# A change to a kernel

A Trainium2 kernel in raw Bass. Each change is traced through the code before it is run; then its result is given, and at the end why.

## The inputs

From the reference program:

~~~python
kernel_name = 'mk_gnn_resnorm_d4_gnn_r8_1d918b'
~~~

The reference program's inputs, by name, type and shape:

~~~text
x: float32 [12500, 64]
src: int32 [200000]
dst: int32 [200000]
edge_attr_32: float32 [200000, 32]
edge_type_16: int32 [200000]
L0_gnn_W1: float32 [64, 256]
L0_gnn_b1: float32 [256]
L0_gnn_W2: float32 [256, 64]
L0_gnn_b2: float32 [64]
L1_gnn_mW1: float32 [160, 128]
L1_gnn_mb1: float32 [128]
L1_gnn_mW2: float32 [128, 64]
L1_gnn_mb2: float32 [64]
L1_gnn_uW1: float32 [128, 128]
L1_gnn_ub1: float32 [128]
L1_gnn_uW2: float32 [128, 64]
L1_gnn_ub2: float32 [64]
L2_gnn_Wl1: float32 [64, 128]
L2_gnn_Wr1: float32 [64, 128]
L2_gnn_b1: float32 [128]
L2_gnn_gamma1: float32 [128]
L2_gnn_beta1: float32 [128]
L2_gnn_Wl2: float32 [128, 64]
L2_gnn_Wr2: float32 [128, 64]
L2_gnn_b2: float32 [64]
L3_gnn_weight: float32 [16, 64, 64]
~~~

## The kernel

This version passes the check below. Parts that the changes do not touch are left out, as marked.

~~~python
from contextlib import ExitStack
import concourse.bass as bass
from concourse import mybir
from concourse.alu_op_type import AluOpType as ALU
F32 = mybir.dt.float32
I32 = mybir.dt.int32
I16 = mybir.dt.int16
ACT = mybir.ActivationFunctionType
AX = mybir.AxisListType
N = 12500
E = 200000
D = 64
H = 128
DE = 32
R = 16
P = 128
GROUP = 8
SUPER = GROUP * P
SLOTS = 4
SUPERS = -(-E // (SUPER * SLOTS)) * SLOTS
TURNS = SUPERS // SLOTS
CHUNKS = SUPERS * GROUP
UNIT = 250
HALF = UNIT // 2
UNITS = N // UNIT
WIN = P - DE
NPAD = N + P + 44
LAYERS = 5
LN_EPS = 1e-5
BN_EPS = 1e-5
NORM_FLOOR_SQ = 1e-24
RMAX = bass.bass_isa.ReduceOp.max
SPANS_READY, TABLES_READY, PREP_READY = 6, 43, 45
ROWS_OUT = 4 * 16
CHAIN = [6, 4, 4, 12, 4]
def gnn_kernel(nc, x, xT, src_c, dst_c, dst_r, type_c, efT, W1, b1, W2, b2, mW1, mb1, mW2T, mb2,
               uW1, ub1, uW2, ub2, Wl1, Wr1, sb1, gamma, beta, Wl2, Wr2, sb2, Wrel, out):
    ctx = ExitStack()
    with ctx:
        def sb(name, shape, dt=F32):
            return ctx.enter_context(nc.sbuf_tensor(name, shape, dt))
        def sem(name):
            return ctx.enter_context(nc.semaphore(name))
        def dram(name, shape, dt=F32):
            return nc.dram_tensor(name, shape, dt, kind="Internal").ap()
# ... lines 46 to 48 left out
        h_tab = dram("h_tab", [N, D])
        rel_tab = dram("rel_tab", [N * R, D])
        dst_rows = dram("dst_rows", [1, (SUPERS + 2) * SUPER], I16)
        X = sb("X", [P, 2 * UNITS, D + 1])
        AGG = sb("AGG", [P, NPAD])
        HT = sb("HT", [P, N])
        INV = sb("INV", [P, 2 * UNITS])
        SRC = sb("SRC", [P, CHUNKS + SLOTS * GROUP], I32)
        IDX3 = sb("IDX3", [P, CHUNKS + SLOTS * GROUP], I32)
        DREL = sb("DREL", [P, SUPERS + 1, GROUP])
        FIRST = sb("FIRST", [P, SUPERS + 2])
        FIRSTP = sb("FIRSTP", [P, SUPERS + 2])
        FIRST_I = sb("FIRST_I", [1, SUPERS + 2], I32)
        WINS_I = sb("WINS_I", [1, SUPERS + 2], I32)
        DONE_I = sb("DONE_I", [1, TURNS + 1], I32)
        FRONT_I = sb("FRONT_I", [1, TURNS], I32)
        IDXB = sb("IDXB", [P, SLOTS, GROUP], I32)
        G = sb("G", [P, SLOTS, GROUP, P])
        OH = sb("OH", [P, 2, GROUP, WIN])
        DCUR = sb("DCUR", [P, GROUP])
        FCUR = sb("FCUR", [P, 1])
        TICK = sb("TICK", [1, SLOTS])
        MIXT = HT[:, 0:2 * SUPER].rearrange("p (b e) -> p b e", b=2)
        o = 2 * SUPER
        MIXW = HT[:, o:o + 2 * H].rearrange("p (b n) -> p b n", b=2)
        o += 2 * H
        MOREW = HT[0:WIN, o:o + H]
        o += H
        HID = HT[:, o:o + 2 * SUPER].rearrange("p (b e) -> p b e", b=2)
        o += 2 * SUPER
        DROW = HT[0:WIN, o:o + SUPER].bitcast(I16).rearrange("p (b e) -> p b e", b=2)
        o += SUPER
        DI = HT[:, o:o + CHUNKS].bitcast(I32)
        o += CHUNKS
        DF = HT[:, o:o + CHUNKS]
        o += CHUNKS
        T1 = HT[:, o:o + CHUNKS].bitcast(I32)
        o += CHUNKS
        DST16 = HT[:, o:o + CHUNKS // 2].bitcast(I16)
        FA = sb("FA", [1, 2, SUPERS])
        IOTA = sb("IOTA", [P, P])
        PIOTA = sb("PIOTA", [P, 1])
        IDENT = sb("IDENT", [P, P])
        ONES = sb("ONES", [P, HALF])
        ZERO = sb("ZERO", [P, UNIT])
# ... lines 94 to 97 left out
        b2r, ub2r, sb2r = rows[:, 0:D], rows[:, D:2 * D], rows[:, 2 * D:3 * D]
# ... lines 99 to 112 left out
        wl2 = sb("wl2", [P, D])
        wr2 = sb("wr2", [P, D])
        wrel = sb("wrel", [D, R * D])
        Z = sb("Z", [P, UNIT])
        XU = sb("XU", [P, 2, D + 1])
        IU = sb("IU", [P, 2])
        XT = sb("XT", [D + 1, UNIT])
        POS = sb("POS", [P, 2 * UNIT])
        NEG = sb("NEG", [P, 2 * UNIT])
        HB = POS[:, :].rearrange("p (b n) -> p b n", b=2)
        Y = sb("Y", [P, 2, H])
        Y2 = sb("Y2", [P, 2, H])
        XS = sb("XS", [P, 2, D])
        ST6 = sb("ST6", [P, 2, 6])
        MV = sb("MV", [P, 2, 2])
        SS = sb("SS", [P, 2])
        VE = sb("VE", [P, 2])
        SQ = sb("SQ", [P, 2])
        RS = sb("RS", [P, 2])
        STG = sb("STG", [P, 2, R * D])
        MM = STG[:, 0, 0:2 * SUPERS]
        MR = STG[:, 1, 0:2 * SUPERS]
        BST = sb("BST", [P, UNITS, 6])
        BMV = sb("BMV", [P, 2])
        BT = sb("BT", [P, 4])
        BSC = sb("BSC", [P, 1])
        BSH = sb("BSH", [P, 1])
        def pb(name, shape):
            return ctx.enter_context(nc.psum_tensor(name, shape, F32))
        PH = [pb("PH0", [P, SUPER]), pb("PH1", [P, SUPER])]
        PAG = [pb("PAG0", [P, 512]), pb("PAG1", [P, 512])]
        NA = pb("NA", [P, 512])
        NB = pb("NB", [P, 512])
        PT = NB[:, 256:256 + UNIT]
        x_in = sem("x_in")
        src_in = sem("src_in")
        loaded = sem("loaded")
        agg_zero = sem("agg_zero")
        zero_ready = sem("zero_ready")
        const_pool = sem("const_pool")
        prep = sem("prep")
        spans_out = sem("spans_out")
        rows_out = sem("rows_out")
        products = sem("products")
        idx_staged = [sem(f"idx_staged{h}") for h in range(SLOTS)]
        gathered = [sem(f"gathered{h}") for h in range(SLOTS)]
        released = sem("released")
# ... lines 160 to 162 left out
        pool_go, act_go, dve_go = sem("pool_go"), sem("act_go"), sem("dve_go")
# ... lines 164 to 193 left out
        bn_hot = sem("bn_hot")
        bn_map = sem("bn_map")
        bn_out = sem("bn_out")
        bn_stored = [sem("bn_stored0"), sem("bn_stored1")]
        l3_hot, l3_products, l3_scaled = sem("l3_hot"), sem("l3_products"), sem("l3_scaled")
# ... lines 199 to 210 left out
        ALL_LOADED = 16 * (len(early) + 1)
        block = ctx.enter_context(nc.Block())
        def rows_of(tab, u):
            return tab[bass.ds(u * UNIT, UNIT), :].rearrange("(a p) c -> p a c", p=HALF)
        def within(at):
            return nc.s_assert_within(at, 0, N)
        def unit_of_turn(eng, i):
            return [eng.value_load(DONE_I[0:1, bass.ds(i + k, 1)], min_val=0, max_val=UNITS) for k in range(2)]
        def stage_of_turn(eng, turn_units, node, h):
            lo, hi = turn_units
            with eng.If(hi > lo):
                node(nc.s_assert_within(lo, 0, UNITS - 1), h)
        def last_units(eng, node):
            lo = eng.value_load(DONE_I[0:1, TURNS:TURNS + 1], min_val=0, max_val=UNITS)
            with eng.Fori(lo, UNITS) as u:
                for h in range(SLOTS):
                    node(nc.s_assert_within(u, 0, UNITS - 1), h)
        STORE = [32, 16, 0, 16, 16]
        def all_stored(p):
            return STORE[p] * (UNITS + 1)
        def slot_gathered(p, i):
            return i * (16 * GROUP) + 16 * GROUP * (TURNS * p + 1)
        @block.sync
        def _(sp):
            sp.dma_start(SRC[:, 0:CHUNKS], src_c).then_inc(src_in, 16)
            sp.dma_start(DI, dst_c).then_inc(x_in, 16)
            sp.dma_start(T1, dst_r).then_inc(x_in, 16)
            for tile, array in early:
                sp.dma_start(tile, array).then_inc(loaded, 16)
            sp.wait_ge(agg_zero, 1)
            sp.dma_start(AGG[0:D, 0:N], xT).then_inc(loaded, 16)
            sp.wait_ge(zero_ready, 1)
            sp.dma_start(near_tab[N:N + P, :], ZERO[:, 0:H]).then_inc(rows_out, 16)
            sp.dma_start(near_tab[N + P:NPAD, :], ZERO[0:NPAD - N - P, 0:H]).then_inc(rows_out, 16)
            sp.wait_ge(prep, 1)
            sp.dma_start(dst_rows[0, 0:SUPERS * SUPER].rearrange("(p c) -> p c", p=P), DST16).then_inc(rows_out, 16)
            sp.dma_start(dst_rows[0, SUPERS * SUPER:].rearrange("(p c) -> p c", p=P),
                         ZERO[:, 0:GROUP].bitcast(I16)).then_inc(rows_out, 16)
            def stream(s, b):
                w0 = sp.value_load(FIRST_I[0:1, bass.ds(s, 1)], min_val=0, max_val=N)
                sp.dma_start(MIXT[WIN:P, b, :], efT[:, bass.ds(s * SUPER, SUPER)]).then_inc(ef_in[b], 16)
                sp.dma_start(DROW[:, b, :], dst_rows[:, bass.ds(s * SUPER, SUPER)].to_broadcast([WIN, SUPER]))\
                  .then_inc(ef_in[b], 16)
                sp.dma_start(MIXW[0:WIN, b, :], near_tab[bass.ds(w0, WIN), :]).then_inc(ef_in[b], 16)
                n = sp.value_load(WINS_I[0:1, bass.ds(s, 1)], min_val=1, max_val=P + 4)
                with sp.If(n > 1):
                    with sp.Fori(1, n) as it:
                        sp.reg_add(more, more, 1)
                        sp.wait_ge(more_done, sp.snap(more))
                        sp.dma_start(MOREW, near_tab[bass.ds(within(w0 + it * WIN), WIN), :])\
                          .then_inc(more_in, 16)
                    sp.wait_ge(more_done, sp.snap(sp.snap(more) + 1))
                    sp.sem_inc(sp_go, 1)
            more = sp.alloc_register("sp_more")
            sp.reg_mov(more, 0)
            for p in range(LAYERS):
                numbers = IDX3 if p == 4 else SRC
                if p == 0:
                    sp.wait_ge(const_pool, 4)
                    sp.wait_ge(src_in, 16)
                if p == 4:
                    sp.wait_ge(prep, TABLES_READY)
                for h in range(SLOTS):
                    if p:
                        sp.wait_ge(gathered[h], 16 * GROUP * TURNS * p)
                        sp.wait_ge(idx_staged[h], 16 * (TURNS + 1) * p)
                    sp.dma_start(IDXB[:, h, :], numbers[:, h * GROUP:(h + 1) * GROUP]).then_inc(idx_staged[h], 16)
                if p == 1:
                    sp.wait_ge(rows_out, ROWS_OUT)
                    sp.wait_ge(prep, TABLES_READY)
                    sp.wait_ge(stored[0], all_stored(0))
                    stream(0, 0)
# ... lines 283 to 291 left out
                            sp.sem_inc(sp_go, 1)
                            stream(i * SLOTS + (h + 2), h % 2)
                if p == 2:
                    with sp.Fori(0, UNITS // 2) as i:
                        for b in range(2):
                            sp.wait_ge(bn_out, i * 2 + (b + 3))
                            sp.dma_start(rows_of(h_tab, i * 2 + b),
                                         STG[0:HALF, b, 0:2 * D].rearrange("p (a c) -> p a c", a=2))\
                              .then_inc(bn_stored[b], 16)
            for h in range(SLOTS):
                sp.wait_ge(idx_staged[h], 16 * (TURNS + 1) * LAYERS)
            sp.wait_ge(stored[4], all_stored(4))
        @block.gpsimd
        def _(pool):
            nc.gpsimd.iota(IOTA[:, :], [[1, P]], base=0, channel_multiplier=0,
                           allow_small_or_imprecise_dtypes=True).then_inc(const_pool, 1)
            nc.gpsimd.iota(PIOTA[:, :], [[0, 1]], base=0, channel_multiplier=1,
                           allow_small_or_imprecise_dtypes=True).then_inc(const_pool, 1)
            nc.gpsimd.memset(SRC[:, CHUNKS:], 0).then_inc(const_pool, 1)
            nc.gpsimd.memset(IDX3[:, CHUNKS:], 0).then_inc(const_pool, 1)
            pool.wait_ge(prep, SPANS_READY)
            nc.gpsimd.partition_all_reduce(MR, MM, P, RMAX).then_inc(spans_out, 1)
            tabs = [x, far_tab, x2_tab, h_tab, rel_tab]
            for p in range(LAYERS):
                if p == 0:
                    pool.wait_ge(const_pool, 4)
                if p == 1:
                    pool.wait_ge(stored[0], all_stored(0))
                if p == 2:
                    pool.wait_ge(stored[1], all_stored(1))
                if p == 3:
                    for b in range(2):
                        pool.wait_ge(bn_stored[b], 16 * (UNITS // 2))
                if p == 4:
                    pool.wait_ge(stored[3], all_stored(3))
                w = tabs[p].shape[1]
                with pool.Fori(0, TURNS) as i:
                    for h in range(SLOTS):
                        pool.wait_ge(idx_staged[h], i * 16 + 16 * ((TURNS + 1) * p + 1))
                        pool.wait_ge(released, i * SLOTS + (SUPERS * p + h + 1))
                        pool.sem_inc(pool_go, 1)
                        for j in range(GROUP):
                            pool.indirect_dma_start(
                                out=G[:, h, j, 0:w], out_offset=None, in_=tabs[p],
                                in_offset=bass.IndirectOffsetOnAxis(ap=IDXB[:, h, j:j + 1], axis=0),
                            ).then_inc(gathered[h], 16)
        @block.scalar
        def _(act):
            def root(p, u, n=1, k=0):
                act.wait_ge(var_ready[p], u * n + (k + 1))
                nc.scalar.activation(SQ[0:HALF, :], VE[0:HALF, :], ACT.Sqrt).then_inc(root_ready[p], 1)
            def flip_copy(p, u):
                m = D + 1 if p == 1 else D
                act.wait_ge(flipped[p], u + 1)
                nc.scalar.activation(XT[0:m, :], PT[0:m, :], ACT.Copy).then_inc(flip_copied[p], 1)
            def tile_free(p, u):
                act.wait_ge(stored[p], u * STORE[p] + STORE[p])
                act.sem_inc(act_go, 1)
# ... lines 350 to 379 left out
            def node2(u, stage):
# ... lines 381 to 389 left out
                if stage == 3:
                    act.wait_ge(l2_flipped, u + 1)
                    act.sem_inc(act_go, 1)
                    nc.scalar.activation(HT[:, bass.ds(u * UNIT, UNIT)], NA[:, 0:UNIT], ACT.Copy).then_inc(l2_kept, 1)
            def normalized_hidden(u, b, ready):
                nc.scalar.activation(HB[:, b, :], HT[:, bass.ds(u * UNIT, UNIT)], ACT.Relu,
                                     bias=BSH[:, 0:1], scale=BSC[:, 0:1]).then_inc(ready, 1)
            def batch_norm_table():
                act.wait_ge(bn_var, 1)
                nc.scalar.activation(BT[:, 1:2], BT[:, 0:1], ACT.Sqrt).then_inc(bn_root, 1)
                act.wait_ge(bn_ready, 1)
                act.wait_ge(l2_kept, UNITS)
                act.sem_inc(act_go, 1)
                with act.Fori(0, UNITS // 2) as i:
                    for b in range(2):
                        act.wait_ge(bn_map, i * 2 + (b + 1))
                        act.sem_inc(act_go, 1)
                        normalized_hidden(i * 2 + b, b, bn_hot)
            def node3(u, stage):
                if stage == 0:
                    normalized_hidden(u, 0, l3_hot)
                if stage == 1:
                    act.wait_ge(l3_products, u + 1)
                    for a in range(2):
                        last = nc.scalar.activation(Y2[0:HALF, a, 0:D], NB[0:HALF, a * D:(a + 1) * D], ACT.Copy,
                                                    scale=IU[0:HALF, a:a + 1])
                    last.then_inc(l3_scaled, 1)
                if stage == 2:
                    for k in range(3):
                        root(3, u, 3, k)
                if stage == 3:
                    flip_copy(3, u)
                    tile_free(3, u)
                    for k in range(4):
                        act.wait_ge(l3_map, u * 4 + (k + 1))
                        nc.scalar.activation(STG[0:HALF, k // 2, (k % 2) * 512:(k % 2) * 512 + 512],
                                             (NA, NB)[k % 2][0:HALF, :], ACT.Copy).then_inc(l3_map_copied, 1)
                    act.wait_ge(l3_map_copied, u * 4 + 4)
                    act.dma_start(rows_of(rel_tab.rearrange("(n r) d -> n (r d)", r=R), u), STG[0:HALF, :, :])\
                       .then_inc(stored[3], 16)
            def node4(u, stage):
                if stage == 2:
                    root(4, u)
                if stage == 3:
                    act.wait_ge(x_new[4], u + 1)
                    act.dma_start(rows_of(out, u), XS[0:HALF, :, :]).then_inc(stored[4], 16)
            node = [node0, node1, node2, node3, node4]
            for p in range(LAYERS):
                if STORE[p]:
                    act.sem_inc(stored[p], STORE[p])
            act.wait_ge(loaded, ALL_LOADED)
            act.wait_ge(prep, TABLES_READY)
            act.sem_inc(act_go, 1)
            for p in range(LAYERS):
                if p == 2:
                    act.wait_ge(ef_in[1], 48 * (SUPERS // 2 + 1))
                if p == 3:
                    act.wait_ge(bn_map, UNITS + 2)
                with act.Fori(0, TURNS) as i:
                    turn_units = unit_of_turn(act, i)
                    for h in range(SLOTS):
                        if p == 1:
                            act.wait_ge(mixed, i * SLOTS + (h + 2))
                            nc.scalar.activation(HID[:, h % 2, :], HID[:, h % 2, :], ACT.Relu).then_inc(relu_done, 1)
                        stage_of_turn(act, turn_units, node[p], h)
                last_units(act, node[p])
# ... lines 456 to 458 left out
        def _(dve):
            step = [0]
            def link(ins):
                step[0] += 1
                ins.then_inc(prep, 1)
                dve.wait_ge(prep, step[0])
            nc.vector.memset(ZERO[:, :], 0.0).then_inc(zero_ready, 1)
            nc.vector.memset(AGG[:, :], 0.0).then_inc(agg_zero, 1)
            nc.vector.memset(ONES[:, :], 1.0)
            nc.vector.memset(rows[:, 3 * D:3 * D + H], 0.0)
            nc.vector.memset(G[:, :, :, D:P], 1.0).then_inc(released, 1)
            dve.sem_inc(released, SLOTS - 1)
            dve.wait_ge(x_in, 32)
            link(nc.vector.tensor_copy(DST16, T1))
            link(nc.vector.tensor_copy(DF, DI))
            DFv = DF.rearrange("p (s j) -> p s j", j=GROUP)
# ... lines 475 to 478 left out
            assert step[0] == SPANS_READY
            dve.wait_ge(spans_out, 1)
            link(nc.vector.memset(WINS_I[:, SUPERS:], 1))
            link(nc.vector.tensor_scalar_mul(FIRST[:, 0:SUPERS], MR[:, SUPERS:], -1.0))
            dve.wait_ge(const_pool, 2)
            link(nc.vector.tensor_scalar(FIRSTP[:, :], FIRST[:, :], PIOTA[:, 0:1], None, ALU.add))
            link(nc.vector.tensor_copy(FIRST_I[:, :], FIRST[0:1, :]))
            link(nc.vector.tensor_tensor(DREL[:, 0:SUPERS, :], DFv,
# ... lines 487 to 504 left out
            link(nc.vector.tensor_scalar(FA[:, 1 - a, 0:TURNS], FA[:, a, 0:TURNS], -(UNIT - 1) / 2, 1.0 / UNIT,
                                         ALU.add, ALU.mult))
            link(nc.vector.tensor_scalar_max(FA[:, a, 0:TURNS], FA[:, 1 - a, 0:TURNS], 0.0))
            link(nc.vector.tensor_copy(FRONT_I[:, 0:TURNS], FA[:, a, 0:TURNS]))
            link(nc.vector.memset(FRONT_I[:, 0:1], 0))
            turn_no = IOTA[0:1, 0:TURNS]
            room = 64
            here = slice(room, room + TURNS)
            link(nc.vector.memset(FA[:, :, :], float(N)))
            link(nc.vector.tensor_tensor(FA[:, 0, here], FRONT_I[:, :], turn_no, ALU.subtract))
            a = 0
            for k in (1, 2, 4, 8, 16, 32):
                link(nc.vector.tensor_tensor(FA[:, 1 - a, here], FA[:, a, here],
                                             FA[:, a, room - k:room - k + TURNS], ALU.min))
                a = 1 - a
            link(nc.vector.tensor_tensor(DONE_I[:, 1:], FA[:, a, here], turn_no, ALU.add))
            link(nc.vector.memset(DONE_I[:, 0:1], 0))
            dve.wait_ge(src_in, 16)
            dve.wait_ge(loaded, ALL_LOADED)
            link(nc.vector.tensor_scalar(DI, SRC[:, 0:CHUNKS], float(R), None, ALU.mult))
# ... lines 525 to 527 left out
            dve.wait_ge(products, 1)
            link(nc.vector.tensor_copy(mu[:, :], NA[:, 0:H]))
            link(nc.vector.tensor_copy(u1[D:D + 1, :], NB[0:1, 0:H]))
            dve.sem_inc(mixed, 1)
            dve.sem_inc(added, 2)
            assert step[0] == PREP_READY, step[0]
            far = dve.alloc_register("dve_far")
# ... lines 535 to 538 left out
            def far_link(ins):
                ins.then_inc(far_step, 1)
                dve.reg_add(steps, steps, 1)
                dve.wait_ge(far_step, dve.snap(steps))
                dve.sem_inc(dve_go, 1)
            def one_hot(b, d):
                return nc.vector.tensor_tensor(OH[:, b, :, :], IOTA[:, 0:WIN].unsqueeze(1).to_broadcast([P, GROUP, WIN]),
                                               d.unsqueeze(2).to_broadcast([P, GROUP, WIN]), ALU.is_equal)
            def targets(s):
                return DREL[:, bass.ds(s, 1), :].rearrange("p a j -> p (a j)")
            def add_window(b, m, at):
                dst = AGG[0:m, bass.ds(at, WIN)]
                return nc.vector.tensor_tensor(dst, dst, PAG[b][0:m, 0:WIN], ALU.add)
# ... lines 552 to 569 left out
            def release(h):
                nc.vector.memset(TICK[:, h:h + 1], 0.0).then_inc(released, 1)
            def hot_T(t, b, uses, first=False):
                dve.wait_ge(ef_in[b], uses * 48)
                if not first:
                    dve.wait_ge(pre_done, t)
                dve.sem_inc(dve_go, 1)
                nc.vector.tensor_scalar(MIXT[0:WIN, b, :], DROW[:, b, :], FIRSTP[0:WIN, bass.ds(t, 1)], None,
                                        ALU.is_equal).then_inc(hotT_ready, 1)
            def more_hot_T(t, b):
                n = dve.value_load(WINS_I[0:1, bass.ds(t, 1)], min_val=1, max_val=P + 4)
                with dve.If(n > 1):
                    dve.wait_ge(pre_done, t + 2)
                    far_link(nc.vector.tensor_scalar(FCUR[:, :], FIRSTP[:, bass.ds(t, 1)], 0.0, None, ALU.add))
                    with dve.Fori(1, n) as it:
                        far_link(nc.vector.tensor_scalar(FCUR[:, :], FCUR[:, :], float(WIN), None, ALU.add))
                        dve.reg_add(more, more, 1)
                        dve.wait_ge(more_done, dve.snap(more))
                        nc.vector.tensor_scalar(MIXT[0:WIN, b, :], DROW[:, b, :], FCUR[0:WIN, 0:1], None,
                                                ALU.is_equal).then_inc(more_hot, 1)
                    dve.wait_ge(more_done, dve.snap(dve.snap(more) + 1))
                    dve.sem_inc(dve_go, 1)
            def move(dst, src_):
                return nc.vector.tensor_scalar(dst, src_, 1.0, None, ALU.mult)
            def steps_of(p, u, before=0):
                count = [before]
                def run(*instructions):
                    count[0] += 1
                    instructions[-1].then_inc(chain[p], 1)
                    dve.wait_ge(chain[p], u * CHAIN[p] + count[0])
                def done():
                    assert count[0] == CHAIN[p], (p, count[0])
                return run, done
            def fetch(p, u, m):
                move(Z[0:m, :], AGG[0:m, bass.ds(u * UNIT, UNIT)])
                if p in (2, 3):
                    move(IU[0:HALF, :], INV[0:HALF, bass.ds(u * 2, 2)])
                last = move(XU[0:HALF, :, :] if p else XU[0:HALF, :, 0:D],
                            X[0:HALF, bass.ds(u * 2, 2), :] if p else X[0:HALF, bass.ds(u * 2, 2), 0:D])
                last.then_inc(staged[p], 1)
                dve.wait_ge(staged[p], u + 1)
                nc.vector.tensor_scalar(AGG[:, bass.ds(u * UNIT, UNIT)], ZERO[:, :], 0.0, None, ALU.add)\
                  .then_inc(cleared[p], 1)
# ... lines 613 to 630 left out
            def inverse_norm(p, u, run, w, n, k):
                y = Y[0:HALF, :, 0:w]
                run(nc.vector.tensor_tensor(Y2[0:HALF, :, 0:w], y, y, ALU.mult))
                run(nc.vector.tensor_reduce(SS[0:HALF, :], Y2[0:HALF, :, 0:w], AX.X, ALU.add))
                nc.vector.tensor_scalar(VE[0:HALF, :], SS[0:HALF, :], NORM_FLOOR_SQ, None, ALU.max)\
                  .then_inc(var_ready[p], 1)
                dve.wait_ge(root_ready[p], u * n + (k + 1))
                run(nc.vector.reciprocal(RS[0:HALF, :], SQ[0:HALF, :]))
            def halves(t, w=D):
                return t.rearrange("p (a c) -> p a c", c=w)
# ... lines 641 to 667 left out
            def node1(u, stage):
                if stage == 0:
                    fetch(1, u, H)
                if stage == 3:
                    run, done = steps_of(1, u)
                    dve.wait_ge(y_ready[1], u + 1)
                    run(nc.vector.tensor_tensor(Y[0:HALF, :, 0:D], halves(NB[0:HALF, 0:2 * D]), XU[0:HALF, :, 0:D],
                                                ALU.add))
                    layer_norm(1, u, run)
                    done()
# ... lines 678 to 696 left out
            def batch_norm_table():
                dve.wait_ge(l2_stats, UNITS)
                nc.vector.bn_aggr(BMV[:, :], BST[:, :, :].rearrange("p u c -> p (u c)")).then_inc(bn_step, 1)
                dve.wait_ge(bn_step, 1)
                nc.vector.tensor_scalar(BT[:, 0:1], BMV[:, 1:2], BN_EPS, None, ALU.add).then_inc(bn_var, 1)
                dve.wait_ge(bn_root, 1)
                nc.vector.reciprocal(BT[:, 2:3], BT[:, 1:2]).then_inc(bn_step, 1)
                dve.wait_ge(bn_step, 2)
                nc.vector.tensor_tensor(BSC[:, :], BT[:, 2:3], gam[:, :], ALU.mult).then_inc(bn_step, 1)
                dve.wait_ge(bn_step, 3)
                nc.vector.tensor_tensor(BT[:, 3:4], BMV[:, 0:1], BSC[:, :], ALU.mult).then_inc(bn_step, 1)
                dve.wait_ge(bn_step, 4)
                nc.vector.tensor_tensor(BSH[:, :], bet[:, :], BT[:, 3:4], ALU.subtract).then_inc(bn_ready, 1)
                def rows_out_of_psum(u, b, first):
                    dve.wait_ge(bn_map, u + 3)
                    if not first:
                        dve.wait_ge(bn_stored[b], (u - b) * 8)
                    move(STG[0:HALF, b, 0:2 * D], (NA, NB)[b][0:HALF, 0:2 * D]).then_inc(bn_out, 1)
                for b in range(2):
                    rows_out_of_psum(b, b, True)
                with dve.Fori(1, UNITS // 2) as i:
                    for b in range(2):
                        rows_out_of_psum(i * 2 + b, b, False)
            def node3(u, stage):
                if stage == 0:
                    fetch(3, u, D)
                if stage == 1:
                    run, done = steps_of(3, u)
                    dve.wait_ge(l3_scaled, u + 1)
                    run(nc.vector.tensor_tensor(Y[0:HALF, :, 0:D], halves(NA[0:HALF, 0:2 * D]), Y2[0:HALF, :, 0:D],
                                                ALU.add))
                    dve.sem_inc(dve_go, 1)
                if stage == 2:
                    run, done = steps_of(3, u, 1)
                    for k in range(2):
                        inverse_norm(3, u, run, D, 3, k)
                        run(*[nc.vector.scalar_tensor_tensor(Y[0:HALF, a_, 0:D], Y[0:HALF, a_, 0:D],
                                                             RS[0:HALF, a_:a_ + 1], XU[0:HALF, a_, 0:D],
                                                             ALU.mult, ALU.add) for a_ in range(2)])
                    layer_norm(3, u, run, 3, 2)
                    done()
            def node4(u, stage):
                if stage == 0:
                    fetch(4, u, D)
                if stage == 2:
                    run, done = steps_of(4, u)
                    dve.wait_ge(y_ready[4], u + 1)
                    run(nc.vector.tensor_tensor(Y[0:HALF, :, 0:D], halves(NB[0:HALF, 0:2 * D]), XU[0:HALF, :, 0:D],
                                                ALU.add))
                    layer_norm(4, u, run)
                    done()
            node = [node0, node1, node2, node3, node4]
            one_hot(0, targets(0)).then_inc(onehot_ready, 1)
            for p in range(LAYERS):
# ... lines 751 to 757 left out
                    hot_T(0, 0, 1, first=True)
                    more_hot_T(0, 0)
                with dve.Fori(0, TURNS) as i:
                    turn_units = unit_of_turn(dve, i)
                    for h in range(SLOTS):
                        if p == 1:
                            hot_T(i * SLOTS + (h + 1), (h + 1) % 2, i * (SLOTS // 2) + ((h + 1) // 2 + 1))
                            dve.wait_ge(pre_done, i * SLOTS + (h + 2))
                            dve.wait_ge(gathered[h], slot_gathered(p, i))
                            nc.vector.tensor_tensor(HID[:, h % 2, :], PH[h % 2][:, :],
                                                    G[:, h, :, :].rearrange("p j c -> p (j c)"), ALU.add)\
# ... lines 769 to 788 left out
        def _(pe):
            def mm(dst, lhsT, rhs, start=True, stop=True):
                return nc.tensor.matmul(dst, lhsT, rhs, start=start, stop=stop, skip_group_check=True)
            def with_bias(dst, lhsT, rhs, bias):
                mm(dst, lhsT, rhs, stop=False)
                return mm(dst, ONES[0:1, 0:HALF], bias, start=False)
            def half(a):
                return slice(a * HALF, (a + 1) * HALF)
# ... lines 797 to 809 left out
            def sum_window(p, h, m):
                msg = HID[:, h % 2, :].rearrange("p (j c) -> p j c", j=GROUP) if p == 1 else G[:, h, :, :]
                for j in range(GROUP):
                    last = mm(PAG[h % 2][0:m, 0:WIN], msg[:, j, 0:m], OH[:, h % 2, j, :], j == 0, j == GROUP - 1)
                return last
# ... lines 815 to 827 left out
            def pre(t, b, uses, first=False):
                n = pe.value_load(WINS_I[0:1, bass.ds(t, 1)], min_val=1, max_val=P + 4)
                pe.wait_ge(ef_in[b], uses * 48)
                pe.wait_ge(hotT_ready, t + 1)
                if not first:
                    pe.wait_ge(mixed, t)
                pe.sem_inc(pe_go, 1)
                for j in range(GROUP):
                    c = slice(j * P, (j + 1) * P)
                    last = mm(PH[b][:, c], MIXT[:, b, c], MIXW[:, b, :], j % 4 == 0, j % 4 == 3)
                last.then_inc(pre_done, 1)
                with pe.If(n > 1):
                    with pe.Fori(1, n) as it:
                        pe.reg_add(more, more, 1)
                        window = pe.snap(more)
                        landed = pe.snap(window * 16)
                        pe.wait_ge(more_in, landed)
                        pe.wait_ge(more_hot, window)
                        for j in range(GROUP):
                            c = slice(j * P, (j + 1) * P)
                            last = mm(PH[b][:, c], MIXT[0:WIN, b, c], MOREW, False, j % 4 == 3)
                        last.then_inc(more_done, 1)
            def flip(p, tile, m):
                for a in range(2):
                    last = mm(PT[0:m, half(a)], tile[0:HALF, a, 0:m], IDENT[0:HALF, 0:HALF])
                last.then_inc(flipped[p], 1)
# ... lines 854 to 903 left out
                        last = mm(NA[:, half(a)], Y2[0:HALF, a, :], IDENT[0:HALF, 0:HALF])
                    last.then_inc(l2_flipped, 1)
            def batch_norm_table():
                with pe.Fori(0, UNITS // 2) as i:
                    for b in range(2):
                        pe.wait_ge(bn_hot, i * 2 + (b + 1))
                        pe.wait_ge(bn_out, i * 2 + (b + 1))
                        for a in range(2):
                            last = mm((NA, NB)[b][0:HALF, a * D:(a + 1) * D], HB[:, b, half(a)], wl2[:, :])
                        last.then_inc(bn_map, 1)
            def node3(u, stage):
                if stage == 1:
                    pe.wait_ge(staged[3], u + 1)
                    pe.wait_ge(l3_hot, u + 1)
                    for a in range(2):
                        mm(NB[0:HALF, a * D:(a + 1) * D], Z[0:D, half(a)], IDENT[0:D, 0:D])
                        last = with_bias(NA[0:HALF, a * D:(a + 1) * D], HB[:, 0, half(a)], wr2[:, :], sb2r)
                    last.then_inc(l3_products, 1)
                if stage == 3:
                    pe.wait_ge(x_new[3], u + 1)
                    flip(3, XS, D)
                    pe.wait_ge(flip_copied[3], u + 1)
                    for k in range(4):
                        if k >= 2:
                            pe.wait_ge(l3_map_copied, u * 4 + (k - 1))
                        mm((NA, NB)[k % 2][0:HALF, :], XT[0:D, half(k // 2)],
                           wrel[:, (k % 2) * 512:(k % 2) * 512 + 512]).then_inc(l3_map, 1)
            def node4(u, stage):
                if stage == 1:
                    pe.wait_ge(staged[4], u + 1)
                    for a in range(2):
                        last = mm(NB[0:HALF, a * D:(a + 1) * D], Z[0:D, half(a)], IDENT[0:D, 0:D])
                    last.then_inc(y_ready[4], 1)
            node = [node0, node1, node2, node3, node4]
            for p in range(LAYERS):
                m = (D + 1, H, D, D, D)[p]
                if p == 1:
                    pre(0, 0, 1, first=True)
                with pe.Fori(0, TURNS) as i:
                    turn_units = unit_of_turn(pe, i)
                    for h in range(SLOTS):
                        n = pe.value_load(WINS_I[0:1, bass.ds(i * SLOTS + h, 1)], min_val=1, max_val=P + 4)
                        if p == 1:
# ... lines 947 to 952 left out
def kernel(x, src, dst, edge_attr_32, edge_type_16, L0_gnn_W1, L0_gnn_b1, L0_gnn_W2, L0_gnn_b2,
# ... lines 954 to 959 left out
    def padded(a, last, fill):
        a = np.asarray(a)
        out = np.full(a.shape[:-1] + (last,), fill, a.dtype)
        out[..., :a.shape[-1]] = a
        return out
    def by_chunk(a, fill):
        return padded(a, CHUNKS * P, fill).reshape(CHUNKS, P).T
    def column(a):
        return np.asarray(a).reshape(-1, 1)
    def row(a):
        return np.asarray(a).reshape(1, -1)
# ... lines 971 to 983 left out
    args = [nc.dram_tensor(f"in_{name}", a.shape, mybir.dt.from_np(a.dtype), kind="ExternalInput").ap()
            for name, a in arrays.items()]
    out = nc.dram_tensor("out", (N, D), F32, kind="ExternalOutput").ap()
# ... lines 987 to 990 left out
~~~

## The check

Each version is built for the chip and then run in the instruction-level simulator with its race detector on. The run must end, and the outputs must be finite and agree with the reference within bounds. A version can fail by a data race, a semaphore race, a deadlock, NaN or inf, wrong values, a read of memory that it has not written, or a refusal by the build. The simulator fills memory that was never written with NaN and refuses most reads of bytes that still belong to an earlier tile. The race detector takes semaphore waits and drains, with what follows from them, as order. Queue order serves between TensorE's matmuls and transposes, except in the row-tile case below; on another engine it does not order a compute instruction's write after an earlier compute instruction's read, whatever the distance. It also counts as data races, when nothing orders them, two engines on one PSUM bank and 32-partition quadrant, reads included; two matmuls from different row tiles of one tiling mode into one bank and quadrant; and two Pool instructions in which different Q7 cores both read or both write the same 16 partitions, the cores being counted from each operand's start partition. A wait on an engine's compute instruction covers its earlier compute instructions. Most reads of SBUF or PSUM bytes last written under another tensor's name are refused, padding included.

## Change 1, to the kernel above

~~~diff
--- before.py
+++ after.py
@@ -25,12 +25,14 @@
 UNITS = N // UNIT
 WIN = P - DE
 NPAD = N + P + 44
+BN_UNITS = 5
+BN_STEPS = UNITS // BN_UNITS
 LAYERS = 5
 LN_EPS = 1e-5
 BN_EPS = 1e-5
 NORM_FLOOR_SQ = 1e-24
 RMAX = bass.bass_isa.ReduceOp.max
-SPANS_READY, TABLES_READY, PREP_READY = 6, 43, 45
+SPANS_READY, TABLES_READY, PREP_READY = 6, 33, 35
 ROWS_OUT = 4 * 16
 CHAIN = [6, 4, 4, 12, 4]
 def gnn_kernel(nc, x, xT, src_c, dst_c, dst_r, type_c, efT, W1, b1, W2, b2, mW1, mb1, mW2T, mb2,
@@ -61,7 +63,6 @@
         FIRST_I = sb("FIRST_I", [1, SUPERS + 2], I32)
         WINS_I = sb("WINS_I", [1, SUPERS + 2], I32)
         DONE_I = sb("DONE_I", [1, TURNS + 1], I32)
-        FRONT_I = sb("FRONT_I", [1, TURNS], I32)
         IDXB = sb("IDXB", [P, SLOTS, GROUP], I32)
         G = sb("G", [P, SLOTS, GROUP, P])
         OH = sb("OH", [P, 2, GROUP, WIN])
@@ -85,6 +86,8 @@
         T1 = HT[:, o:o + CHUNKS].bitcast(I32)
         o += CHUNKS
         DST16 = HT[:, o:o + CHUNKS // 2].bitcast(I16)
+        HBN = G[:, :, :, :].rearrange("p h j c -> p (h j c)")[:, 0:2 * BN_UNITS * UNIT]\
+            .rearrange("p (b n) -> p b n", b=2)
         FA = sb("FA", [1, 2, SUPERS])
         IOTA = sb("IOTA", [P, P])
         PIOTA = sb("PIOTA", [P, 1])
@@ -119,7 +122,7 @@
         XT = sb("XT", [D + 1, UNIT])
         POS = sb("POS", [P, 2 * UNIT])
         NEG = sb("NEG", [P, 2 * UNIT])
-        HB = POS[:, :].rearrange("p (b n) -> p b n", b=2)
+        HB = POS[:, 0:UNIT]
         Y = sb("Y", [P, 2, H])
         Y2 = sb("Y2", [P, 2, H])
         XS = sb("XS", [P, 2, D])
@@ -214,17 +217,23 @@
             return tab[bass.ds(u * UNIT, UNIT), :].rearrange("(a p) c -> p a c", p=HALF)
         def within(at):
             return nc.s_assert_within(at, 0, N)
-        def unit_of_turn(eng, i):
+        def units_of_turn(eng, i):
             return [eng.value_load(DONE_I[0:1, bass.ds(i + k, 1)], min_val=0, max_val=UNITS) for k in range(2)]
         def stage_of_turn(eng, turn_units, node, h):
             lo, hi = turn_units
             with eng.If(hi > lo):
                 node(nc.s_assert_within(lo, 0, UNITS - 1), h)
+                if h == SLOTS - 1:
+                    second = eng.snap(lo + 1)
+                    with eng.If(hi > second):
+                        units(eng, second, hi, node)
+        def units(eng, lo, hi, node):
+            with eng.Fori(lo, hi) as u:
+                for h in range(SLOTS):
+                    node(nc.s_assert_within(u, 0, UNITS - 1), h)
         def last_units(eng, node):
             lo = eng.value_load(DONE_I[0:1, TURNS:TURNS + 1], min_val=0, max_val=UNITS)
-            with eng.Fori(lo, UNITS) as u:
-                for h in range(SLOTS):
-                    node(nc.s_assert_within(u, 0, UNITS - 1), h)
+            units(eng, lo, UNITS, node)
         STORE = [32, 16, 0, 16, 16]
         def all_stored(p):
             return STORE[p] * (UNITS + 1)
@@ -235,9 +244,12 @@
             sp.dma_start(SRC[:, 0:CHUNKS], src_c).then_inc(src_in, 16)
             sp.dma_start(DI, dst_c).then_inc(x_in, 16)
             sp.dma_start(T1, dst_r).then_inc(x_in, 16)
+            sp.wait_ge(const_pool, 2)
+            sp.wait_ge(src_in, 16)
+            for h in range(SLOTS):
+                sp.dma_start(IDXB[:, h, :], SRC[:, h * GROUP:(h + 1) * GROUP]).then_inc(idx_staged[h], 16)
             for tile, array in early:
                 sp.dma_start(tile, array).then_inc(loaded, 16)
-            sp.wait_ge(agg_zero, 1)
             sp.dma_start(AGG[0:D, 0:N], xT).then_inc(loaded, 16)
             sp.wait_ge(zero_ready, 1)
             sp.dma_start(near_tab[N:N + P, :], ZERO[:, 0:H]).then_inc(rows_out, 16)
@@ -265,15 +277,11 @@
             sp.reg_mov(more, 0)
             for p in range(LAYERS):
                 numbers = IDX3 if p == 4 else SRC
-                if p == 0:
-                    sp.wait_ge(const_pool, 4)
-                    sp.wait_ge(src_in, 16)
                 if p == 4:
                     sp.wait_ge(prep, TABLES_READY)
-                for h in range(SLOTS):
-                    if p:
-                        sp.wait_ge(gathered[h], 16 * GROUP * TURNS * p)
-                        sp.wait_ge(idx_staged[h], 16 * (TURNS + 1) * p)
+                for h in range(SLOTS if p else 0):
+                    sp.wait_ge(gathered[h], 16 * GROUP * TURNS * p)
+                    sp.wait_ge(idx_staged[h], 16 * (TURNS + 1) * p)
                     sp.dma_start(IDXB[:, h, :], numbers[:, h * GROUP:(h + 1) * GROUP]).then_inc(idx_staged[h], 16)
                 if p == 1:
                     sp.wait_ge(rows_out, ROWS_OUT)
@@ -292,49 +300,55 @@
                             sp.sem_inc(sp_go, 1)
                             stream(i * SLOTS + (h + 2), h % 2)
                 if p == 2:
-                    with sp.Fori(0, UNITS // 2) as i:
+                    with sp.Fori(0, BN_STEPS // 2) as i:
                         for b in range(2):
                             sp.wait_ge(bn_out, i * 2 + (b + 3))
-                            sp.dma_start(rows_of(h_tab, i * 2 + b),
-                                         STG[0:HALF, b, 0:2 * D].rearrange("p (a c) -> p a c", a=2))\
+                            sp.dma_start(h_tab[bass.ds((i * 2 + b) * (BN_UNITS * UNIT), BN_UNITS * UNIT), :]
+                                         .rearrange("(a p) c -> p a c", p=HALF),
+                                         STG[0:HALF, b, 0:2 * BN_UNITS * D].rearrange("p (a c) -> p a c", c=D))\
                               .then_inc(bn_stored[b], 16)
             for h in range(SLOTS):
                 sp.wait_ge(idx_staged[h], 16 * (TURNS + 1) * LAYERS)
             sp.wait_ge(stored[4], all_stored(4))
         @block.gpsimd
         def _(pool):
+            nc.gpsimd.memset(SRC[:, CHUNKS:], 0).then_inc(const_pool, 1)
+            nc.gpsimd.memset(IDX3[:, CHUNKS:], 0).then_inc(const_pool, 1)
             nc.gpsimd.iota(IOTA[:, :], [[1, P]], base=0, channel_multiplier=0,
                            allow_small_or_imprecise_dtypes=True).then_inc(const_pool, 1)
             nc.gpsimd.iota(PIOTA[:, :], [[0, 1]], base=0, channel_multiplier=1,
                            allow_small_or_imprecise_dtypes=True).then_inc(const_pool, 1)
-            nc.gpsimd.memset(SRC[:, CHUNKS:], 0).then_inc(const_pool, 1)
-            nc.gpsimd.memset(IDX3[:, CHUNKS:], 0).then_inc(const_pool, 1)
-            pool.wait_ge(prep, SPANS_READY)
-            nc.gpsimd.partition_all_reduce(MR, MM, P, RMAX).then_inc(spans_out, 1)
+            def gathers(p, i, h):
+                pool.wait_ge(idx_staged[h], i * 16 + 16 * ((TURNS + 1) * p + 1))
+                pool.wait_ge(released, i * SLOTS + (SUPERS * p + h + 1))
+                pool.sem_inc(pool_go, 1)
+                for j in range(GROUP):
+                    pool.indirect_dma_start(
+                        out=G[:, h, j, 0:tabs[p].shape[1]], out_offset=None, in_=tabs[p],
+                        in_offset=bass.IndirectOffsetOnAxis(ap=IDXB[:, h, j:j + 1], axis=0),
+                    ).then_inc(gathered[h], 16)
             tabs = [x, far_tab, x2_tab, h_tab, rel_tab]
             for p in range(LAYERS):
-                if p == 0:
-                    pool.wait_ge(const_pool, 4)
                 if p == 1:
                     pool.wait_ge(stored[0], all_stored(0))
                 if p == 2:
                     pool.wait_ge(stored[1], all_stored(1))
                 if p == 3:
                     for b in range(2):
-                        pool.wait_ge(bn_stored[b], 16 * (UNITS // 2))
+                        pool.wait_ge(bn_stored[b], 16 * (BN_STEPS // 2))
                 if p == 4:
                     pool.wait_ge(stored[3], all_stored(3))
-                w = tabs[p].shape[1]
-                with pool.Fori(0, TURNS) as i:
+                start = 0
+                if p == 0:
                     for h in range(SLOTS):
-                        pool.wait_ge(idx_staged[h], i * 16 + 16 * ((TURNS + 1) * p + 1))
-                        pool.wait_ge(released, i * SLOTS + (SUPERS * p + h + 1))
-                        pool.sem_inc(pool_go, 1)
-                        for j in range(GROUP):
-                            pool.indirect_dma_start(
-                                out=G[:, h, j, 0:w], out_offset=None, in_=tabs[p],
-                                in_offset=bass.IndirectOffsetOnAxis(ap=IDXB[:, h, j:j + 1], axis=0),
-                            ).then_inc(gathered[h], 16)
+                        gathers(0, 0, h)
+                        if h == 1:
+                            pool.wait_ge(prep, SPANS_READY)
+                            nc.gpsimd.partition_all_reduce(MR, MM, P, RMAX).then_inc(spans_out, 1)
+                    start = 1
+                with pool.Fori(start, TURNS) as i:
+                    for h in range(SLOTS):
+                        gathers(p, i, h)
         @block.scalar
         def _(act):
             def root(p, u, n=1, k=0):
@@ -391,8 +405,8 @@
                     act.wait_ge(l2_flipped, u + 1)
                     act.sem_inc(act_go, 1)
                     nc.scalar.activation(HT[:, bass.ds(u * UNIT, UNIT)], NA[:, 0:UNIT], ACT.Copy).then_inc(l2_kept, 1)
-            def normalized_hidden(u, b, ready):
-                nc.scalar.activation(HB[:, b, :], HT[:, bass.ds(u * UNIT, UNIT)], ACT.Relu,
+            def normalized_hidden(tile, first, ready):
+                nc.scalar.activation(tile, HT[:, bass.ds(first, tile.shape[1])], ACT.Relu,
                                      bias=BSH[:, 0:1], scale=BSC[:, 0:1]).then_inc(ready, 1)
             def batch_norm_table():
                 act.wait_ge(bn_var, 1)
@@ -400,14 +414,14 @@
                 act.wait_ge(bn_ready, 1)
                 act.wait_ge(l2_kept, UNITS)
                 act.sem_inc(act_go, 1)
-                with act.Fori(0, UNITS // 2) as i:
+                with act.Fori(0, BN_STEPS // 2) as i:
                     for b in range(2):
                         act.wait_ge(bn_map, i * 2 + (b + 1))
                         act.sem_inc(act_go, 1)
-                        normalized_hidden(i * 2 + b, b, bn_hot)
+                        normalized_hidden(HBN[:, b, :], (i * 2 + b) * (BN_UNITS * UNIT), bn_hot)
             def node3(u, stage):
                 if stage == 0:
-                    normalized_hidden(u, 0, l3_hot)
+                    normalized_hidden(HB, u * UNIT, l3_hot)
                 if stage == 1:
                     act.wait_ge(l3_products, u + 1)
                     for a in range(2):
@@ -437,16 +451,18 @@
             for p in range(LAYERS):
                 if STORE[p]:
                     act.sem_inc(stored[p], STORE[p])
+            act.wait_ge(zero_ready, 1)
+            nc.scalar.copy(AGG[D:P, 0:N].rearrange("p (u n) -> p u n", n=UNIT),
+                           ZERO[D:P, :].unsqueeze(1).to_broadcast([P - D, UNITS, UNIT])).then_inc(agg_zero, 1)
+            nc.scalar.copy(AGG[:, N:NPAD], ZERO[:, 0:NPAD - N]).then_inc(agg_zero, 1)
             act.wait_ge(loaded, ALL_LOADED)
             act.wait_ge(prep, TABLES_READY)
             act.sem_inc(act_go, 1)
             for p in range(LAYERS):
                 if p == 2:
                     act.wait_ge(ef_in[1], 48 * (SUPERS // 2 + 1))
-                if p == 3:
-                    act.wait_ge(bn_map, UNITS + 2)
                 with act.Fori(0, TURNS) as i:
-                    turn_units = unit_of_turn(act, i)
+                    turn_units = units_of_turn(act, i)
                     for h in range(SLOTS):
                         if p == 1:
                             act.wait_ge(mixed, i * SLOTS + (h + 2))
@@ -462,12 +478,10 @@
                 step[0] += 1
                 ins.then_inc(prep, 1)
                 dve.wait_ge(prep, step[0])
-            nc.vector.memset(ZERO[:, :], 0.0).then_inc(zero_ready, 1)
-            nc.vector.memset(AGG[:, :], 0.0).then_inc(agg_zero, 1)
             nc.vector.memset(ONES[:, :], 1.0)
             nc.vector.memset(rows[:, 3 * D:3 * D + H], 0.0)
-            nc.vector.memset(G[:, :, :, D:P], 1.0).then_inc(released, 1)
-            dve.sem_inc(released, SLOTS - 1)
+            nc.vector.memset(G[:, :, :, D:D + 1], 1.0).then_inc(released, SLOTS)
+            nc.vector.memset(ZERO[:, :], 0.0).then_inc(zero_ready, 1)
             dve.wait_ge(x_in, 32)
             link(nc.vector.tensor_copy(DST16, T1))
             link(nc.vector.tensor_copy(DF, DI))
@@ -480,7 +494,7 @@
             dve.wait_ge(spans_out, 1)
             link(nc.vector.memset(WINS_I[:, SUPERS:], 1))
             link(nc.vector.tensor_scalar_mul(FIRST[:, 0:SUPERS], MR[:, SUPERS:], -1.0))
-            dve.wait_ge(const_pool, 2)
+            dve.wait_ge(const_pool, 4)
             link(nc.vector.tensor_scalar(FIRSTP[:, :], FIRST[:, :], PIOTA[:, 0:1], None, ALU.add))
             link(nc.vector.tensor_copy(FIRST_I[:, :], FIRST[0:1, :]))
             link(nc.vector.tensor_tensor(DREL[:, 0:SUPERS, :], DFv,
@@ -505,20 +519,8 @@
             link(nc.vector.tensor_scalar(FA[:, 1 - a, 0:TURNS], FA[:, a, 0:TURNS], -(UNIT - 1) / 2, 1.0 / UNIT,
                                          ALU.add, ALU.mult))
             link(nc.vector.tensor_scalar_max(FA[:, a, 0:TURNS], FA[:, 1 - a, 0:TURNS], 0.0))
-            link(nc.vector.tensor_copy(FRONT_I[:, 0:TURNS], FA[:, a, 0:TURNS]))
-            link(nc.vector.memset(FRONT_I[:, 0:1], 0))
-            turn_no = IOTA[0:1, 0:TURNS]
-            room = 64
-            here = slice(room, room + TURNS)
-            link(nc.vector.memset(FA[:, :, :], float(N)))
-            link(nc.vector.tensor_tensor(FA[:, 0, here], FRONT_I[:, :], turn_no, ALU.subtract))
-            a = 0
-            for k in (1, 2, 4, 8, 16, 32):
-                link(nc.vector.tensor_tensor(FA[:, 1 - a, here], FA[:, a, here],
-                                             FA[:, a, room - k:room - k + TURNS], ALU.min))
-                a = 1 - a
-            link(nc.vector.tensor_tensor(DONE_I[:, 1:], FA[:, a, here], turn_no, ALU.add))
-            link(nc.vector.memset(DONE_I[:, 0:1], 0))
+            link(nc.vector.tensor_copy(DONE_I[:, 1:], FA[:, a, 0:TURNS]))
+            link(nc.vector.memset(DONE_I[:, 0:2], 0))
             dve.wait_ge(src_in, 16)
             dve.wait_ge(loaded, ALL_LOADED)
             link(nc.vector.tensor_scalar(DI, SRC[:, 0:CHUNKS], float(R), None, ALU.mult))
@@ -528,6 +530,7 @@
             dve.wait_ge(products, 1)
             link(nc.vector.tensor_copy(mu[:, :], NA[:, 0:H]))
             link(nc.vector.tensor_copy(u1[D:D + 1, :], NB[0:1, 0:H]))
+            dve.wait_ge(agg_zero, 2)
             dve.sem_inc(mixed, 1)
             dve.sem_inc(added, 2)
             assert step[0] == PREP_READY, step[0]
@@ -707,14 +710,14 @@
                 nc.vector.tensor_tensor(BT[:, 3:4], BMV[:, 0:1], BSC[:, :], ALU.mult).then_inc(bn_step, 1)
                 dve.wait_ge(bn_step, 4)
                 nc.vector.tensor_tensor(BSH[:, :], bet[:, :], BT[:, 3:4], ALU.subtract).then_inc(bn_ready, 1)
-                def rows_out_of_psum(u, b, first):
-                    dve.wait_ge(bn_map, u + 3)
+                def rows_out_of_psum(k, b, first):
+                    dve.wait_ge(bn_map, k + 3)
                     if not first:
-                        dve.wait_ge(bn_stored[b], (u - b) * 8)
-                    move(STG[0:HALF, b, 0:2 * D], (NA, NB)[b][0:HALF, 0:2 * D]).then_inc(bn_out, 1)
+                        dve.wait_ge(bn_stored[b], (k - b) * 8)
+                    move(STG[0:HALF, b, 0:2 * BN_UNITS * D], PH[b][0:HALF, 0:2 * BN_UNITS * D]).then_inc(bn_out, 1)
                 for b in range(2):
                     rows_out_of_psum(b, b, True)
-                with dve.Fori(1, UNITS // 2) as i:
+                with dve.Fori(1, BN_STEPS // 2) as i:
                     for b in range(2):
                         rows_out_of_psum(i * 2 + b, b, False)
             def node3(u, stage):
@@ -758,7 +761,7 @@
                     hot_T(0, 0, 1, first=True)
                     more_hot_T(0, 0)
                 with dve.Fori(0, TURNS) as i:
-                    turn_units = unit_of_turn(dve, i)
+                    turn_units = units_of_turn(dve, i)
                     for h in range(SLOTS):
                         if p == 1:
                             hot_T(i * SLOTS + (h + 1), (h + 1) % 2, i * (SLOTS // 2) + ((h + 1) // 2 + 1))
@@ -904,12 +907,12 @@
                         last = mm(NA[:, half(a)], Y2[0:HALF, a, :], IDENT[0:HALF, 0:HALF])
                     last.then_inc(l2_flipped, 1)
             def batch_norm_table():
-                with pe.Fori(0, UNITS // 2) as i:
+                with pe.Fori(0, BN_STEPS // 2) as i:
                     for b in range(2):
                         pe.wait_ge(bn_hot, i * 2 + (b + 1))
                         pe.wait_ge(bn_out, i * 2 + (b + 1))
-                        for a in range(2):
-                            last = mm((NA, NB)[b][0:HALF, a * D:(a + 1) * D], HB[:, b, half(a)], wl2[:, :])
+                        for a in range(2 * BN_UNITS):
+                            last = mm(PH[b][0:HALF, a * D:(a + 1) * D], HBN[:, b, half(a)], wl2[:, :])
                         last.then_inc(bn_map, 1)
             def node3(u, stage):
                 if stage == 1:
@@ -917,7 +920,7 @@
                     pe.wait_ge(l3_hot, u + 1)
                     for a in range(2):
                         mm(NB[0:HALF, a * D:(a + 1) * D], Z[0:D, half(a)], IDENT[0:D, 0:D])
-                        last = with_bias(NA[0:HALF, a * D:(a + 1) * D], HB[:, 0, half(a)], wr2[:, :], sb2r)
+                        last = with_bias(NA[0:HALF, a * D:(a + 1) * D], HB[:, half(a)], wr2[:, :], sb2r)
                     last.then_inc(l3_products, 1)
                 if stage == 3:
                     pe.wait_ge(x_new[3], u + 1)
@@ -940,7 +943,7 @@
                 if p == 1:
                     pre(0, 0, 1, first=True)
                 with pe.Fori(0, TURNS) as i:
-                    turn_units = unit_of_turn(pe, i)
+                    turn_units = units_of_turn(pe, i)
                     for h in range(SLOTS):
                         n = pe.value_load(WINS_I[0:1, bass.ds(i * SLOTS + h, 1)], min_val=1, max_val=P + 4)
                         if p == 1:
~~~

### Trace

1. Hunks in order.
 - Constants: BN_UNITS=5, BN_STEPS=10; TABLES_READY 43→33, PREP_READY 45→35.
 - FRONT_I is dropped. HBN is a view of G, `0:2500` columns. HB becomes `POS[:, 0:UNIT]`.
 - `stage_of_turn` may run further units at h=3 through `units`.
 - SP: first IDXB stagings move forward; the agg_zero wait goes; the batch-norm store handles 1250 rows.
 - Pool: memsets before iotas; turn 0 of pass 0 is peeled, with the all-reduce after h=1; bn_stored target 80.
 - ACT: 1250-column normalisation into HBN; AGG zeroing; the pass 3 wait on bn_map goes.
 - DVE: G memset narrowed to column D with `released` +4; const_pool wait 4; DONE_I taken straight from FA; agg_zero wait 2; STG move of 640 columns from PH.
 - PE: ten matmuls per step into PH[b].

2. Link count. Removed: the FRONT_I copy and memset (2), FA memset, subtract, six min steps, DONE_I add, DONE_I memset, so 12. Added: 2. The difference is 10, so 43→33 and 45→35. `assert step[0] == PREP_READY` agrees. Lines 525 to 527 are unchanged.

3. DONE_I. SUPERS=196, TURNS=49, so DONE_I has 50 entries. `DONE_I[:, 1:]` takes 49 values from `FA[:, a, 0:TURNS]`, and then `DONE_I[:, 0:2]` becomes 0. Each is linked. The old table was the same front limited to one unit a turn; the new one reaches the front itself, so no unit is taken before the old front allowed. Turn 48 begins at edge 196608 of 200000, and the front is a floor of a node below 12500 over 250, at most 49. So `last_units` keeps at least one unit.

4. Extra units. Can two back-to-back units within a turn deadlock or overwrite? With lo=10, hi=12: stages 0 to 3 of unit 10 run at h=0..3, then `units(eng, 11, 12, node)` runs all four stages on ACT, DVE and PE alike. The old table left at least two units for `last_units`, so consecutive units without a turn between were already the form. For node3: ACT writes HB for u+1 after `l3_products` u+1 counts have been waited for in unit u; PE overwrites NA after `l3_hot`, issued by ACT behind its l3_map_copied wait. All engines place the extra work at the same point as stage 3, which already waits in both directions. add_super, node0, node1 and node2 are partly left out, so their waits are not visible. No printed line opposes it.

5. Early staging. SP waits `const_pool, 2`, now the two memsets, and `src_in, 16`. The four DMAs raise idx_staged[h] to 16, as before. Pool waits idx_staged ≥16 and released ≥h+1. Pool reached const_pool 2 with no wait in front, so there is no cycle. After h=1 it waits prep 6, which DVE reaches from x_in alone. Then `spans_out`, then h=2,3, then `Fori(1, 49)`. The count is again 49 turns. IOTA and PIOTA are covered by DVE's `const_pool, 4` before FIRSTP.

6. G's ones. Pass 0 reads `0:m` with m=65: columns 0..63 come from the gather, column 64 from the memset. Columns 65 to 127 are not read then; pass 1 reads all 128 after a gather whose table is declared in the omitted lines, added as 1024 columns. The memset counts +4 on completion, the value `released` had before through two updates. The Trainium skill's rule of thumb says compute semaphores go by 1, but other increments here (`sem_inc(stored[p], STORE[p])`) are larger, so a refusal is only a small risk.

7. AGG. Three writers: xT DMA on `0:64, 0:N`; ACT on `64:128, 0:N`, a [64,50,250] copy; ACT on `:, N:NPAD`, 172 columns from ZERO's 250. The regions are disjoint. ACT reads ZERO after `zero_ready, 1`. DVE waits loaded and then `agg_zero, 2` before any add. Every byte has an order before its first read.

8. HBN over G. Is PE still reading G for pass 2 when ACT writes HBN? ACT waits `l2_kept, UNITS`, whose last count follows l2_flipped for the last unit; PE issues that in `last_units`, behind every sum_window, and a wait on an instruction covers the earlier ones. Pass 3 gathers wait bn_stored ≥ 80 on both. A bn_stored count follows SP's read, after bn_out, after bn_map, after PE's reads of HBN. Closed on both sides. The destroyed ones column is no longer used: m is 64 in passes 2 to 4.

9. Step counts, with bn_map and bn_out starting at 2, as the old waits imply (lines left out). Step 0: ACT needs bn_map ≥1, PE bn_hot 1 and bn_out 1. Step 2: ACT needs bn_map 3 (step 0's matmuls), PE needs bn_out 3 (move 0), DVE needs bn_stored[0] ≥16. Step 9: DVE needs bn_map 12=2+10, bn_stored[1] ≥64; SP needs bn_out 12. Totals are 5×16=80 per b. They agree.

10. PSUM. Ten 64-column outputs: a=7 ends at 512 and a=8 starts there, so none crosses a bank. Each has start true, which by the Trainium skill's PSUM page clears bits and not data, so earlier slices stay. PH0 and PH1 hold separate banks, so DVE's move beside PE's next step does not collide. Earlier PH reads by DVE in pass 1 precede bn_ready, which reaches PE through ACT's bn_hot.

11. Shapes. `half(9)` is 1125:1250 inside 1250. Column a, partition p holds node step·1250+a·125+p; the store's `(a p) c -> p a c` matches. 9·1250+1250=12500. STG has 1024 columns for 640.

12. Removed `bn_map, UNITS + 2`. It kept ACT from HB while PE read it. PE now reads HBN. Does STG need it? ACT first writes STG in node3 stage 3 behind l3_map; turn 0 has no units, and PE's turn 0 sums use gathers that followed bn_stored. Therefore the store's read comes first. POS's earlier users lie before bn_ready and l2_flipped.

13. Forecast: no fault stands in the printed lines. The riskiest new access is ACT's write of HBN into G, closed by `act.wait_ge(l2_kept, UNITS)` and by Pool's bn_stored wait. Residual doubt lies in the multi-unit turns through omitted node bodies. The version should pass.

Verdict before the run: it passes the check (chance of passing: 82 in 100).

### Result

The version passed the check.

## Why change 1 passed

A near version failed with a semaphore race:

~~~text
SemaphoreRace: Pool (I-851) waits for semaphore $118 released >= 1, which can be met by DVE (I-3019) (incremented it to 1) and also by DVE (I-3020) (incremented it to 4): on hardware the wait may pass after either.
~~~

From that version to this one:

~~~diff
--- before.py
+++ after.py
@@ -319,15 +319,13 @@
             nc.gpsimd.iota(PIOTA[:, :], [[0, 1]], base=0, channel_multiplier=1,
                            allow_small_or_imprecise_dtypes=True).then_inc(const_pool, 1)
-            def gathers(p, i, h, chunks=GROUP):
+            def gathers(p, i, h):
                 pool.wait_ge(idx_staged[h], i * 16 + 16 * ((TURNS + 1) * p + 1))
                 pool.wait_ge(released, i * SLOTS + (SUPERS * p + h + 1))
                 pool.sem_inc(pool_go, 1)
-                for j in range(chunks):
+                for j in range(GROUP):
                     pool.indirect_dma_start(
                         out=G[:, h, j, 0:tabs[p].shape[1]], out_offset=None, in_=tabs[p],
                         in_offset=bass.IndirectOffsetOnAxis(ap=IDXB[:, h, j:j + 1], axis=0),
                     ).then_inc(gathered[h], 16)
-                if chunks < GROUP:
-                    pool.sem_inc(gathered[h], 16 * (GROUP - chunks))
             tabs = [x, far_tab, x2_tab, h_tab, rel_tab]
             for p in range(LAYERS):
@@ -349,9 +347,7 @@
                             nc.gpsimd.partition_all_reduce(MR, MM, P, RMAX).then_inc(spans_out, 1)
                     start = 1
-                with pool.Fori(start, TURNS - 1) as i:
+                with pool.Fori(start, TURNS) as i:
                     for h in range(SLOTS):
                         gathers(p, i, h)
-                for h in range(SLOTS):
-                    gathers(p, TURNS - 1, h, min(GROUP, -(-E // P) - ((TURNS - 1) * SLOTS + h) * GROUP))
         @block.scalar
         def _(act):
@@ -485,6 +481,5 @@
             nc.vector.memset(ONES[:, :], 1.0)
             nc.vector.memset(rows[:, 3 * D:3 * D + H], 0.0)
-            nc.vector.memset(G[:, :, :, D:D + 1], 1.0).then_inc(released, 1)
-            dve.sem_inc(released, SLOTS - 1)
+            nc.vector.memset(G[:, :, :, D:D + 1], 1.0).then_inc(released, SLOTS)
             nc.vector.memset(ZERO[:, :], 0.0).then_inc(zero_ready, 1)
             dve.wait_ge(x_in, 32)
~~~

The easiest place to break is the early start of Pool. `gathers(0, 0, h)` for h=0 and h=1 now runs before `pool.wait_ge(prep, SPANS_READY)`, so the wait on `released` (target h+1) may be reached while DVE is still at its opening memsets. What keeps it right is `nc.vector.memset(G[:, :, :, D:D + 1], 1.0).then_inc(released, SLOTS)`: one completion takes the semaphore from 0 to 4, so targets 1 to 4 each have a single increment that can meet them.

The near version had `.then_inc(released, 1)` followed by `dve.sem_inc(released, SLOTS - 1)`. Its message says the wait for 1 can be met by I-3019 (to 1) or I-3020 (to 4); the steps of 1 and then 3 are those of the memset and the `sem_inc`. The deciding rule is in the message: the wait may pass after either. The Trainium skill's PSUM page explains it: a sequencer-only increment does not wait for the engine instruction before it to complete.

The same two increments stand in the kernel before the change, on a memset of `D:P`. There `pool.wait_ge(prep, SPANS_READY)` came before every gather, and SP passed `sp.wait_ge(prep, 1)` before staging IDXB. A prep count covers DVE's earlier increments, so both had happened before Pool waited. The peel and the earlier IDXB staging together removed that protection for the first two slots.

The trace in hindsight. The forecast was right. Steps 7 to 12 decided most of it: AGG's three writers, HBN over G, the ten-step counts and the PSUM banks hold on recount. The real risk was touched but not closed: step 5 lists "released ≥h+1" before the prep wait without asking which increments can meet it, and step 6 treats the +4 as equal in value to the two updates, missing that one increment removes the race. Step 6's doubt about the increment size is settled for the build and simulator: an increment of 4 on a memset was accepted, although the Trainium skill says compute semaphores go by 1; a chip was not run. Step 4 rested on left-out node bodies and step 9 on inferred starts of 2; the pass bears out the starts, and shows no fault in those bodies on the inputs that were run.

To carry over. When a consumer's first wait is moved ahead of a barrier that used to cover it, check whether several increments, such as an instruction's completion plus a sequencer `sem_inc` behind it, can now meet that wait's target.
